# A change to a kernel

A Trainium2 kernel in Tile for eight cores. Each change is traced through the code before it is run; then its result is given, and at the end why.

## The inputs

From the reference program:

~~~python
kernel_name = 'mk_seq_preln_d2_jaxref_r8_0decce'
~~~

The reference program's inputs, by name, type and shape, before any split over the cores:

~~~text
L0_attn_x: bfloat16 [8, 512, 128]
L0_attn_w_qkv: bfloat16 [384, 128]
L0_attn_w_proj: bfloat16 [128, 128]
L0_attn_b_proj: bfloat16 [128]
L0_ffn_Wr: bfloat16 [128, 8]
L0_ffn_br: bfloat16 [8]
L0_ffn_W1: bfloat16 [8, 128, 128]
L0_ffn_b1: bfloat16 [8, 128]
L0_ffn_W2: bfloat16 [8, 128, 128]
L0_ffn_b2: bfloat16 [8, 128]
L1_attn_Wq: bfloat16 [128, 128]
L1_attn_bq: bfloat16 [128]
L1_attn_Wk: bfloat16 [128, 128]
L1_attn_bk: bfloat16 [128]
L1_attn_Wv: bfloat16 [128, 128]
L1_attn_bv: bfloat16 [128]
L1_attn_Wo: bfloat16 [128, 128]
L1_attn_bo: bfloat16 [128]
L1_ffn_w_gate: bfloat16 [352, 128]
L1_ffn_w_up: bfloat16 [352, 128]
L1_ffn_w_down: bfloat16 [128, 352]
~~~

## The kernel

This version passes the check below.

~~~python
import concourse.bass as bass
import concourse.tile as tile
from concourse import mybir
from concourse.masks import make_identity
from concourse.kernels.custom_comms.mesh import tile_mesh_allgather_device
F32 = mybir.dt.float32
BF = mybir.dt.bfloat16
F16 = mybir.dt.float16
I32 = mybir.dt.int32
ALU = mybir.AluOpType
ACTF = mybir.ActivationFunctionType
AX = mybir.AxisListType
P = 128
NT = 4
H = 16
HD = 8
E = 8
CAP = 512.0
EPS = 1e-5
FFI = 352
ICH = [(0, 128), (128, 128), (256, 96)]
BIG = 1.0e30
XBIAS = 11.0
CMARGIN = 1.007
WARM_OFF = -2000
DEN_MIN = 1.0e-4
MAGIC = 1.5 * 2.0**22
ALL = [list(range(8))]
def input_shard_spec():
    c = ("core_a", "core_b", "hbm")
    return {"L0_attn_x": (c, None, None), "L1_ffn_w_gate": (c, None), "L1_ffn_w_up": (c, None), "L1_ffn_w_down": (c, None)}
class Named:
    def __init__(self, pool):
        self.pool, self.tiles = pool, {}
    def tile(self, shape, dt, name):
        if name not in self.tiles:
            self.tiles[name] = self.pool.tile(shape, dt, name=name)
        return self.tiles[name]
def bcast_rows(ap, n):
    return ap.unsqueeze(0).to_broadcast([n, ap.shape[0]]) if hasattr(ap, "to_broadcast") else ap
def kernel(tc, ins, outs):
    nc = tc.nc
    out = outs[0]
    V, S, G, T = nc.vector, nc.scalar, nc.gpsimd, nc.tensor
    from contextlib import ExitStack
    es = ExitStack()
    with es:
        cst = Named(es.enter_context(tc.sbuf_pool(name="cst", bufs=1)))
        wk = es.enter_context(tc.sbuf_pool(name="wk", bufs=2))
        pp = es.enter_context(tc.sbuf_pool(name="pp", bufs=4))
        k3s = es.enter_context(tc.sbuf_pool(name="k3s", bufs=4))
        psS = es.enter_context(tc.psum_pool(name="psS", bufs=2))
        psO = es.enter_context(tc.psum_pool(name="psO", bufs=1))
        psM = es.enter_context(tc.psum_pool(name="psM", bufs=2))
        psA = es.enter_context(tc.psum_pool(name="psA", bufs=1))
        tail = [False]
        def mtile(shape, dt=F32, early=False):
            if tail[0]:
                return psS.tile(shape, dt, name="s", tag="s")
            if early:
                return psA.tile(shape, dt, name="early", tag="early")
            return psM.tile(shape, dt, name="misc", tag="misc")
        dm = [None]
        def warm(gate, n=1):
            if dm[0] is None:
                return
            w = gate.bitcast(BF)[:, 1:2] if gate.dtype == F32 else gate[:, 0:1]
            with tc.high_priority(offset=WARM_OFF):
                for _ in range(n):
                    T.matmul(dm[0][0:1], lhsT=w, rhs=wT[:, 0:4, :], start=True, stop=True)
        x_bf = cst.tile([P, NT, P], BF, name="x_bf")
        nc.sync.dma_start(out=x_bf[:], in_=ins["L0_attn_x"][0].rearrange("(p t) c -> p t c", t=NT))
        wqkv = cst.tile([P, 3, P], BF, name="wqkv")
        nc.scalar.dma_start(out=wqkv[:], in_=ins["L0_attn_w_qkv"][:, :].rearrange("(k p) c -> p k c", p=P))
        def load_w(name, eng):
            t = cst.tile([P, P], BF, name="w_" + name)
            eng.dma_start(out=t[:], in_=ins[name][:, :])
            return t
        def bc_load(name, n, eng):
            t = cst.tile([P, n], BF, name="b_" + name)
            src = ins[name][:].unsqueeze(0).broadcast_to([P, n])
            eng.dma_start(out=t[:], in_=src)
            return t
        def col_load(name, eng):
            t = cst.tile([P, 1], BF, name="c_" + name)
            eng.dma_start(out=t[:], in_=ins[name][:].unsqueeze(1))
            return t
        wproj = load_w("L0_attn_w_proj", nc.sync)
        bproj = bc_load("L0_attn_b_proj", P, nc.sync)
        wr_bf = cst.tile([P, E], BF, name="wr_bf")
        nc.sync.dma_start(out=wr_bf[:], in_=ins["L0_ffn_Wr"][:, :])
        br_bc = bc_load("L0_ffn_br", E, nc.sync)
        w1 = cst.tile([P, E, P], BF, name="w1")
        nc.sync.dma_start(out=w1[:], in_=ins["L0_ffn_W1"][:, :, :].rearrange("e d f -> d e f"))
        w2 = cst.tile([P, E, P], BF, name="w2")
        nc.sync.dma_start(out=w2[:], in_=ins["L0_ffn_W2"][:, :, :].rearrange("e f d -> f e d"))
        b2pad = cst.tile([P, P], BF, name="b2pad")
        b1m = cst.tile([P, E, P], BF, name="b1m")
        b1t = cst.tile([2 * E, P], BF, name="b1t")
        nc.sync.dma_start(out=b1t[0:E, :], in_=ins["L0_ffn_b1"][:, :])
        nc.sync.dma_start(out=b1t[E : 2 * E, :], in_=ins["L0_ffn_b1"][:, :])
        wa = [load_w("L1_attn_" + n, nc.sync) for n in ("Wq", "Wk", "Wv", "Wo")]
        bv = bc_load("L1_attn_bv", P, nc.sync)
        bcol, bcols = [], []
        for i, n in enumerate(("L1_attn_bk", "L1_attn_bq")):
            tb = col_load(n, nc.sync)
            tf = cst.tile([P, 1], F32, name="bcol%d" % i)
            bcols.append((tf, tb))
            bcol.append(tf)
        bo = bc_load("L1_attn_bo", P, nc.sync)
        wgu = cst.tile([P, P], BF, name="wgu")
        wdn = cst.tile([16, FFI], BF, name="wdn")
        def load_ffn():
            G.tensor_scalar(wgu[:], q3[:, 3, 0:P], 0.0, None, op0=ALU.mult)
            G.tensor_scalar(wdn[:], q3[0:16, 3, 0:FFI], 0.0, None, op0=ALU.mult)
            for i, n in enumerate(("L1_ffn_w_gate", "L1_ffn_w_up")):
                nc.sync.dma_start(out=wgu[44 * i : 44 * i + 44, :], in_=ins[n][:, :])
            nc.sync.dma_start(out=wdn[:], in_=ins["L1_ffn_w_down"][:, :])
        def zero(eng, ap):
            ap = ap.bitcast(F32)
            if eng is S:
                S.activation(ap, zero1[:].broadcast_to([P, ap.shape[1]]), ACTF.Copy)
            else:
                eng.memset(ap, 0.0)
        S.preload_act_table_set("natural_log_exp_and_others")
        vaug = cst.tile([P, NT, H, 2 * HD + 1], BF, name="vaug")
        kz = cst.tile([P, H, NT * P], BF, name="kz")
        kzf = kz[:].rearrange("p h n -> p (h n)")
        ones_bf = cst.tile([P, P], BF, name="ones_bf")
        V.memset(ones_bf[:], 1.0)
        idb = cst.tile([P, P], BF, name="idb")
        V.memset(idb[:], 0.0)
        make_identity(nc, idb[:], nomemset=True)
        zero1 = cst.tile([P, 1], F32, name="zero1")
        V.memset(zero1[:], 0.0)
        onesf = cst.tile([P, P], F32, name="onesf")
        V.memset(onesf[:], 1.0)
        idf = cst.tile([P, P], F32, name="idf")
        G.tensor_copy(idf[:], idb[:])
        for g, eng in ((0, V), (1, S), (2, S)):
            zero(eng, kzf[:, g * 2048 : (g + 1) * 2048])
        hm = cst.tile([P, P], BF, name="hm")
        V.memset(hm[:], 0.0)
        hmf = cst.tile([P, H], F32, name="hmf")
        G.affine_select(hmf[:], onesf[:, 0:H], pattern=[[-HD, H]], compare_op=ALU.is_ge, fill=0.0, base=0, channel_multiplier=1)
        G.affine_select(hm[:, 0:H], hmf[:], pattern=[[HD, H]], compare_op=ALU.is_ge, fill=0.0, base=HD - 1, channel_multiplier=-1)
        rep = []
        for i, slots in enumerate(((0, 3, 2), (1, 2, 1), (0, 2, 1), (2, 3, 1))):
            r_ = cst.tile([P, 4, P], BF, name="rep%d" % i)
            zero(G, r_[:].rearrange("p g k -> p (g k)"))
            rv = r_[:].rearrange("p g (j r d) -> p (g j) r d", j=4, d=HD)
            nrep = len(range(*slots))
            V.tensor_copy(rv[:, :, slots[0] : slots[1] : slots[2], :], idb[:].rearrange("p (h d) -> p h d", d=HD).unsqueeze(2).broadcast_to([P, H, nrep, HD]))
            rep.append(r_)
        tmp4 = cst.tile([P, 4], F32, name="tmp4")
        one24 = cst.tile([P, 1], F32, name="one24")
        G.affine_select(tmp4[:], onesf[:, 0:4], pattern=[[-32, 4]], compare_op=ALU.is_equal, fill=0.0, base=-24, channel_multiplier=1)
        V.tensor_reduce(one24[:, 0:1], tmp4[:], axis=AX.X, op=ALU.add)
        cb = cst.tile([P, NT * P], BF, name="cb")
        zero(G, cb[:])
        sel = cst.tile([P, 2, 4, 4, 32], BF, name="sel")
        svs = []
        for i, sc_ in enumerate((HD**0.5, 128.0**0.5)):
            sv = cst.tile([P, 16], F32, name="sv%d" % i)
            V.memset(sv[:], -sc_)
            svs.append(sv)
        def build_sel(i):
            zero(G, sel[:, i].rearrange("p g j r -> p (g j r)"))
            G.affine_select(sel[:, i, :, :, 24], svs[i][:].rearrange("p (g j) -> p g j", g=4), pattern=[[-4, 4], [-1, 4]], compare_op=ALU.is_equal, fill=0.0, base=0, channel_multiplier=1)
        build_sel(0)
        zero(G, kzf[:, 3 * 2048 : 4 * 2048])
        V.memset(vaug[:, :, :, 2 * HD], 1.0)
        epsm = cst.tile([P, NT], F32, name="epsm")
        V.memset(epsm[:], -0.5)
        half = cst.tile([P, 1], F32, name="half")
        V.memset(half[:], 0.5)
        ohg = cst.tile([P, NT, P], BF, name="ohg")
        def transpose_w(src_ap, dst_ap, rows, eng):
            ps = mtile([P, P], BF)
            T.transpose(ps[: src_ap.shape[1], :rows], src_ap, idb[:rows, :rows])
            if eng is S:
                S.copy(dst_ap, ps[: src_ap.shape[1], :rows])
            else:
                eng.tensor_copy(dst_ap, ps[: src_ap.shape[1], :rows])
        wT = cst.tile([P, 8, P], BF, name="wT")
        for i in range(3):
            transpose_w(wqkv[:, i, :], wT[:, i, :], P, V if i != 1 else S)
        def late_constants():
            V.memset(ohg[:], 0.0)
            G.tensor_copy(wr[:], wr_bf[:])
            G.iota(revi[:], pattern=[[0, NT], [-1, E]], base=E, channel_multiplier=0, allow_small_or_imprecise_dtypes=True)
            zero(G, b2pad[:])
            nc.sync.dma_start(out=b2pad[0:E, :], in_=ins["L0_ffn_b2"][:, :])
            nc.sync.dma_start(out=b2pad[E : 2 * E, :], in_=ins["L0_ffn_b2"][:, :])
            G.tensor_copy(wpf[:, 0, :], wT[:, 3, :])
            zero(G, b1m[:].rearrange("p e f -> p (e f)"))
            G.tensor_copy(b1b[:], b1t[:].unsqueeze(1).broadcast_to([2 * E, E, P]))
            G.affine_select(b1m[0 : 2 * E, :, :], b1b[:], pattern=[[-1, E], [0, P]], compare_op=ALU.is_equal, fill=0.0, base=-E, channel_multiplier=1)
            G.affine_select(b1m[0:E, :, :], b1b[0:E], pattern=[[-1, E], [0, P]], compare_op=ALU.is_equal, fill=-BIG, base=0, channel_multiplier=1)
            G.tensor_copy(idh[:], idb[:])
            G.affine_select(tri_s[:], ones_bf[:], pattern=[[1, P]], compare_op=ALU.is_gt, fill=0.0, base=0, channel_multiplier=-1)
            G.affine_select(tri_i[:], ones_bf[:], pattern=[[1, P]], compare_op=ALU.is_ge, fill=0.0, base=0, channel_multiplier=-1)
            G.affine_select(rm[:], onesf[0:1, 0:1].unsqueeze(2).unsqueeze(3).broadcast_to([1, 8, 8, E]), pattern=[[1, 8], [-1, 8], [0, E]], compare_op=ALU.is_gt, fill=0.0, base=0, channel_multiplier=0)
            G.tensor_copy(rmm[:], rm[:, bass.ds(pid, 1), :, :].rearrange("p a b c -> p (a b) c"))
            build_sel(1)
            for tf, tb in bcols:
                G.tensor_copy(tf[:], tb[:])
        wr = cst.tile([P, E], F32, name="wr")
        revi = cst.tile([P, NT, E], F32, name="revi")
        b1b = cst.tile([2 * E, E, P], BF, name="b1b")
        idh = cst.tile([P, P], F16, name="idh")
        tri_s = cst.tile([P, P], BF, name="tri_s")
        tri_i = cst.tile([P, P], BF, name="tri_i")
        rm = cst.tile([1, 8, 8, E], F32, name="rm")
        rmm = cst.tile([1, 8, E], F32, name="rmm")
        wpf = cst.tile([P, 2, P], F32, name="wpf")
        pid = nc.gpsimd.partition_id()
        def layernorm(xin, dst, ts, act=False, tag=""):
            n = len(ts)
            st = wk.tile([P, NT, 6], F32, name="st" + tag)
            mv = wk.tile([P, NT, 2], F32, name="mv" + tag)
            ve = wk.tile([P, NT], F32, name="ve" + tag)
            rs = wk.tile([P, NT], F32, name="rs" + tag)
            for i, t in enumerate(ts):
                V.bn_stats(st[:, i, :], xin[:, t, :])
                V.bn_aggr(mv[:, i, :], st[:, i, :])
            if act:
                S.activation(ve[:, 0:n], mv[:, 0:n, 1], ACTF.Ln, bias=EPS)
                S.activation(rs[:, 0:n], ve[:, 0:n], ACTF.Exp, scale=-0.5)
            else:
                V.tensor_scalar(ve[:, 0:n], mv[:, 0:n, 1], EPS, None, op0=ALU.add)
                G.tensor_tensor(rs[:, 0:n], ve[:, 0:n], epsm[:, 0:n], op=ALU.pow)
            for i, t in enumerate(ts):
                V.tensor_scalar(dst[:, t, :], xin[:, t, :], mv[:, i, 0:1], rs[:, i : i + 1], op0=ALU.subtract, op1=ALU.mult)
        def xT_split(xn, xTh, xTl, ts):
            ps = mtile([P, NT, P], early=True)
            n = len(ts)
            for i, t in enumerate(ts):
                T.transpose(ps[:, i, :], xn[:, t, :], idf[:])
            src = ps[:, 0:n, :].rearrange("p a b -> p (a b)")
            sl = slice(ts[0] * P, (ts[-1] + 1) * P)
            S.copy(xTh[:, sl], src)
            V.tensor_tensor(xTl[:, sl], src, xTh[:, sl], op=ALU.subtract)
        def split(src, hi, lo, eng=None):
            if eng is S:
                S.copy(hi, src)
            else:
                V.tensor_copy(hi, src)
            V.tensor_tensor(lo, src, hi, op=ALU.subtract)
        q3 = cst.tile([P, 4, NT * P], BF, name="q3")
        fillers, late_fillers = [], []
        def attention(layer, xT, parts, wrow, wkey, wv, bval, bc, scale, post, safe, before_last=lambda: None, after_start=lambda: None):
            xTh, xTl = xT
            hi = [cst.tile([P, NT * P], BF, name="hi%d%d" % (layer, i)) for i in range(2)]
            lo = [cst.tile([P, NT * P], BF, name="lo%d%d" % (layer, i)) for i in range(2)]
            sq = [cst.tile([P, NT * P], BF, name="sq%d%d" % (layer, i)) for i in range(2)]
            pn = [psS.tile([P, 2, NT * P], F32, name="s", tag="s") for i in range(2)]
            k2p = wk.tile([H, 2], F32, name="k2p")
            for n, (c0, c1, feed) in enumerate(parts):
                feed()
                sl = slice(c0, c1)
                pc = [mtile([P, NT * P]) for i in range(2)]
                pv_ = [t[:, 0 : c1 - c0] for t in pc]
                for i, w in enumerate((wkey, wrow)):
                    T.matmul(pv_[i], lhsT=w, rhs=xTh[:, sl], start=True, stop=False)
                for i, w in enumerate((wkey, wrow)):
                    T.matmul(pv_[i], lhsT=w, rhs=xTl[:, sl], start=False, stop=True)
                for i in range(2):
                    bias = {} if bc is None else {"bias": bc[1 - i][:, 0:1]}
                    S.activation(sq[i][:, sl], pv_[i], ACTF.Square, **bias)
                    warm(sq[i][:, sl], 1)
                    T.matmul(pn[i][:, 0, sl], lhsT=hm[:], rhs=sq[i][:, sl], start=True, stop=True)
                for i in range(2):
                    if bc is None:
                        if i == 1:
                            S.copy(hi[i][:, sl], pv_[i])
                        else:
                            V.tensor_copy(hi[i][:, sl], pv_[i])
                        V.tensor_tensor(lo[i][:, sl], pv_[i], hi[i][:, sl], op=ALU.subtract)
                    else:
                        b_ = bc[1 - i][:, 0:1]
                        if i == 1:
                            S.activation(hi[i][:, sl], pv_[i], ACTF.Identity, bias=b_)
                        else:
                            V.tensor_scalar(hi[i][:, sl], pv_[i], b_, None, op0=ALU.add)
                        V.scalar_tensor_tensor(lo[i][:, sl], pv_[i], b_, hi[i][:, sl], op0=ALU.add, op1=ALU.subtract)
                    if i == 0:
                        V.tensor_reduce(k2p[:, n : n + 1], pn[0][0:H, 0, sl], axis=AX.X, op=ALU.max)
            k2 = wk.tile([H, 1], F32, name="k2")
            km_ = k2p[:, 0:1]
            if len(parts) == 2:
                V.tensor_tensor(k2[:], k2p[:, 0:1], k2p[:, 1:2], op=ALU.max)
                km_ = k2[:]
            V.tensor_scalar(k2[:], km_, (scale * CMARGIN) ** 2, 1e-12, op0=ALU.mult, op1=ALU.add)
            cl = wk.tile([H, NT * P], F32, name="cl")
            warm(lo[0][:, parts[-1][0] :], 1)
            S.activation(cl[:], pn[1][0:H, 0, :], ACTF.Ln, scale=k2[:, 0:1], bias=1e-12)
            dm[0] = None
            S.activation(cb[0:H, :], cl[:], ACTF.Exp, scale=0.5)
            if layer:
                tw = wk.tile([1, 1], F32, name="tw")
                S.activation(tw[:], cb[0:1, 0:1], ACTF.Tanh)
            def prep_k(g):
                ps = mtile([P, NT * P])
                T.matmul(ps[:], lhsT=rep[2][:, g, :], rhs=hi[0][:], start=True, stop=False)
                T.matmul(ps[:], lhsT=rep[3][:, g, :], rhs=lo[0][:], start=False, stop=True)
                k3 = k3s.tile([P, NT * P], BF, name="k3")
                V.tensor_scalar(k3[:], ps[:], one24[:, 0:1], None, op0=ALU.add)
                for j in range(4):
                    dst, src = kz[32 * j : 32 * j + 32, 4 * g + j, :], k3[32 * j : 32 * j + 32, :]
                    if g == 3:
                        nc.sync.dma_start(out=dst, in_=src)
                    elif g == 2 and j >= 2:
                        G.tensor_copy(dst, src)
                    else:
                        V.tensor_copy(dst, src)
            def prep_q(g):
                ps = mtile([P, NT * P])
                T.matmul(ps[:], lhsT=rep[0][:, g, :], rhs=hi[1][:], start=True, stop=False)
                T.matmul(ps[:], lhsT=rep[1][:, g, :], rhs=lo[1][:], start=False, stop=False)
                T.matmul(ps[:], lhsT=sel[:, layer, g, :, :].rearrange("p j r -> p (j r)"), rhs=cb[:], start=False, stop=True)
                copy(V if layer and g == 0 else S, q3[:, g, :], ps[:])
            prep_k(0)
            prep_q(0)
            psv = mtile([P, NT, P], early=True)
            for t in range(NT):
                T.matmul(psv[:, t, :], lhsT=xTh[:, t * P : (t + 1) * P], rhs=wv, start=True, stop=False)
                T.matmul(psv[:, t, :], lhsT=xTl[:, t * P : (t + 1) * P], rhs=wv, start=False, stop=True)
            vsrc = psv[:].rearrange("p t (h d) -> p (t h) d", h=H)
            va = vaug[:].rearrange("p t h d -> p (t h) d")
            if bval is not None:
                vf = wk.tile([P, NT, P], F32, name="vf")
                V.tensor_tensor(vf[:], psv[:], bval[:].unsqueeze(1).broadcast_to([P, NT, P]), op=ALU.add)
                vsrc = vf[:].rearrange("p t (h d) -> p (t h) d", h=H)
            split(vsrc, va[:, :, 0:HD], va[:, :, HD : 2 * HD])
            dns = cst.tile([P, NT, H], F32, name="dns%d" % layer)
            if safe:
                after_start()
                for g in range(1, 4):
                    prep_k(g)
                    prep_q(g)
                for nb in range(NT):
                    exact_block(nb, scale, dns, post)
                return
            after_start()
            items = [(nb, hp) for nb in range(NT) for hp in range(H // 2)]
            O = {}
            def emit_s(nb, hp):
                s = psS.tile([P, 2, NT, P], F32, name="s")
                p = pp.tile([P, 2, NT, P], F16, name="p")
                with tc.high_priority(offset=1000000) if layer + nb + hp == 1 and layer else tc.high_priority():
                    for j in range(2):
                        h = hp * 2 + j
                        for mt in range(NT):
                            T.matmul(s[:, j, mt, :], lhsT=kz[:, h, mt * P : (mt + 1) * P], rhs=q3[:, h // 4, nb * P : (nb + 1) * P], start=True, stop=True)
                S.activation(p[:], s[:], ACTF.Exp, scale=scale, bias=XBIAS)
                return p
            def emit_pv(nb, hp, p):
                if hp == 0:
                    O[nb] = psO.tile([P, H, 2 * HD + 1], F32, name="o")
                for j in range(2):
                    h = hp * 2 + j
                    for mt in range(NT):
                        T.matmul(O[nb][:, h, :], lhsT=p[:, j, mt, :], rhs=vaug[:, mt, h, :], start=(mt == 0), stop=(mt == NT - 1))
            def block_done(nb):
                a = wk.tile([P, H, HD], F32, name="a")
                att_norm(O[nb], dns[:, nb, :], a)
                return a
            prev = None
            for k, it in enumerate(items):
                p = emit_s(*it)
                if k == 0:
                    prep_k(1)
                if k < 3:
                    prep_q(k + 1)
                if k < 2:
                    prep_k(k + 2)
                if prev is not None:
                    emit_pv(*prev)
                    if prev[1] == H // 2 - 1:
                        with tc.high_priority():
                            a = block_done(prev[0])
                        post(prev[0], a)
                if k >= 3 and fillers:
                    fillers.pop(0)()
                if k >= 22 and late_fillers:
                    late_fillers.pop(0)()
                prev = (*it, p)
            emit_pv(*prev)
            if layer == 0:
                with tc.high_priority():
                    a = block_done(NT - 1)
            before_last()
            tail[0] = True
            if layer == 0:
                dm[0] = psO.tile([P, 4, P], F32, name="o", tag="o")
                post(NT - 1, a)
            else:
                with tc.high_priority():
                    a = block_done(NT - 1)
                    dm[0] = psO.tile([P, 4, P], F32, name="o", tag="o")
                    post(NT - 1, a)
                    dm[0] = None
            tail[0] = False
        def exact_block(nb, scale, dns, post):
            ob = psO.tile([P, H, 2 * HD + 1], F32, name="o")
            for h in range(H):
                s_ = psM.tile([P, NT * P], F32, name="misc", tag="misc")
                T.matmul(s_[:], lhsT=q3[:, h // 4, nb * P : (nb + 1) * P], rhs=kz[:, h, :], start=True, stop=True)
                rmx = wk.tile([P, 1], F32, name="rmx")
                V.tensor_reduce(rmx[:], s_[:], axis=AX.X, op=ALU.max)
                V.tensor_scalar(rmx[:], rmx[:], -scale, None, op0=ALU.mult)
                pe = wk.tile([P, NT, P], F16, name="pe")
                S.activation(pe[:].rearrange("p a b -> p (a b)"), s_[:], ACTF.Exp, scale=scale, bias=rmx[:, 0:1])
                pt = psS.tile([P, NT, P], F16, name="s", tag="s")
                for mt in range(NT):
                    T.transpose(pt[:, mt, :], pe[:, mt, :], idh[:])
                ptb = wk.tile([P, NT, P], F16, name="ptb")
                V.tensor_copy(ptb[:], pt[:])
                for mt in range(NT):
                    T.matmul(ob[:, h, :], lhsT=ptb[:, mt, :], rhs=vaug[:, mt, h, :], start=(mt == 0), stop=(mt == NT - 1))
            a = wk.tile([P, H, HD], F32, name="a")
            att_norm(ob, dns[:, nb, :], a)
            post(nb, a)
        def copy(eng, dst, src):
            (S.copy if eng is S else eng.tensor_copy)(dst, src)
        def att_norm(o, dn, a):
            rec = wk.tile([P, H], F32, name="rec")
            u = wk.tile([P, H, HD], F32, name="u")
            with tc.high_priority():
                V.tensor_scalar(dn, o[:, :, 2 * HD], 1e-20, None, op0=ALU.max)
                V.tensor_reduce(u[:], o[:, :, 0 : 2 * HD].rearrange("p h (r d) -> p h d r", r=2), axis=AX.X, op=ALU.add)
            V.reciprocal(rec[:], dn)
            V.tensor_tensor(a[:], u[:], rec[:].unsqueeze(2).broadcast_to([P, H, HD]), op=ALU.mult)
        def att_proj(a, wp32, eng=V):
            ps = mtile([P, P], early=True)
            T.transpose(ps[:], a[:].rearrange("p h d -> p (h d)"), idf[:])
            aT = wk.tile([P, P], F32, name="aT")
            copy(eng, aT[:], ps[:])
            pj = mtile([P, P], early=True)
            T.matmul(pj[:], lhsT=aT[:], rhs=wp32, start=True, stop=True)
            return pj
        xn0 = cst.tile([P, NT, P], F32, name="xn0")
        layernorm(x_bf, xn0, range(NT), act=True)
        xT0 = [cst.tile([P, NT * P], BF, name="xT0%d" % i) for i in range(2)]
        xT_split(xn0, xT0[0], xT0[1], list(range(NT)))
        xres0 = cst.tile([P, NT, P], F32, name="xres0")
        G.tensor_tensor(xres0[:], x_bf[:], bproj[:].unsqueeze(1).broadcast_to([P, NT, P]), op=ALU.add)
        x1 = cst.tile([P, NT, P], F32, name="x1")
        xn1 = cst.tile([P, NT, P], F32, name="xn1")
        oh = cst.tile([P, NT, E], BF, name="oh")
        ysb = cst.tile([P, NT, P], F32, name="ysb")
        x1o = cst.tile([P, NT, P], F32, name="x1o")
        xdn = cst.tile([P, NT - 1, P], F32, name="xdn")
        def post0(nb, a):
            xres, x1b, xnb, ohb, ohgb, yb = (t[:, nb, :] for t in (xres0, x1, xn1, oh, ohg, ysb))
            first = ExitStack()
            first.enter_context(tc.high_priority())
            pj = att_proj(a, wpf[:, 0, :])
            V.tensor_tensor(x1b, pj[:], xres, op=ALU.add)
            lw = warm if nb == NT - 1 else (lambda g, n=1: None)
            layernorm(x1b.unsqueeze(1), xnb.unsqueeze(1), [0])
            pt = mtile([P, P], early=True)
            T.transpose(pt[:], xnb, idf[:])
            xTf = wk.tile([P, P], F32, name="xTf")
            xTb = wk.tile([P, 2, P], BF, name="xTb")
            V.tensor_copy(xTf[:], pt[:])
            (S.copy if nb == NT - 1 else G.tensor_copy)(xTb[:, 0, :], xTf[:])
            G.tensor_tensor(xTb[:, 1, :], xTf[:], xTb[:, 0, :], op=ALU.subtract)
            pl = mtile([P, E], early=True)
            T.matmul(pl[:], lhsT=xTf[:], rhs=wr[:], start=True, stop=True)
            lg = wk.tile([P, E], F32, name="lg")
            V.tensor_tensor(lg[:], pl[:], br_bc[:], op=ALU.add)
            lw(lg[:], 2)
            mx = wk.tile([P, 1], F32, name="mx")
            V.tensor_reduce(mx[:], lg[:], axis=AX.X, op=ALU.max)
            nmx = wk.tile([P, 1], F32, name="nmx")
            V.tensor_scalar(nmx[:], mx[:], -1.0, None, op0=ALU.mult)
            el = wk.tile([P, E], F32, name="el")
            ssum = wk.tile([P, 1], F32, name="ssum")
            S.activation(el[:], lg[:], ACTF.Exp, bias=nmx[:, 0:1], accum_out=ssum[:])
            key = wk.tile([P, E], F32, name="key")
            V.scalar_tensor_tensor(key[:], lg[:], mx[:, 0:1], revi[:, 0, :], op0=ALU.is_equal, op1=ALU.mult)
            km = wk.tile([P, 1], F32, name="km")
            V.tensor_reduce(km[:], key[:], axis=AX.X, op=ALU.max)
            V.tensor_scalar(ohb, key[:], km[:, 0:1], None, op0=ALU.is_equal)
            if nb == NT - 1:
                exchange()
            first.close()
            V.tensor_scalar(ohgb[:, 0:E], ohb, ssum[:, 0:1], None, op0=ALU.mult)
            V.scalar_tensor_tensor(ohgb[:, E : 2 * E], ohb, ssum[:, 0:1], ohgb[:, 0:E], op0=ALU.mult, op1=ALU.subtract)
            g2 = wk.tile([P, 1], F32, name="g2")
            g1 = wk.tile([P, 1], F32, name="g1")
            V.reciprocal(g1[:], ssum[:])
            V.tensor_tensor(g2[:], g1[:], g1[:], op=ALU.mult)
            pg = mtile([P, P], BF)
            T.transpose(pg[:], ohgb, idb[:])
            ogT = wk.tile([P, P], BF, name="ogT")
            V.tensor_copy(ogT[:], pg[:])
            hsb = wk.tile([P, 2, E, P], BF, name="hsb")
            for half in range(2):
                ph = mtile([P, 4, P])
                for j in range(4):
                    e = half * 4 + j
                    T.matmul(ph[:, j, :], lhsT=w1[:, e, :], rhs=xTb[:, 0, :], start=True, stop=False)
                    T.matmul(ph[:, j, :], lhsT=w1[:, e, :], rhs=xTb[:, 1, :], start=False, stop=False)
                    T.matmul(ph[:, j, :], lhsT=b1m[:, e, :], rhs=ogT[:], start=False, stop=True)
                hs = slice(half * 4, half * 4 + 4)
                S.activation(hsb[:, 0, hs, :], ph[:], ACTF.Relu)
                V.scalar_tensor_tensor(hsb[:, 1, hs, :], ph[:], 0.0, hsb[:, 0, hs, :], op0=ALU.max, op1=ALU.subtract)
            py = mtile([P, P])
            T.matmul(py[:], lhsT=ogT[:], rhs=b2pad[:], start=True, stop=False)
            for i in range(2):
                for e in range(E):
                    T.matmul(py[:], lhsT=hsb[:, i, e, :], rhs=w2[:, e, :], start=False, stop=(i == 1 and e == E - 1))
            V.tensor_scalar(yb, py[:], g2[:, 0:1], None, op0=ALU.mult)
            G.tensor_tensor(x1o[:, nb, :], x1b, bo[:], op=ALU.add)
            if nb < NT - 1:
                xy = wk.tile([P, P], F32, name="xy")
                xa = wk.tile([P, P], F32, name="xa")
                V.scalar_tensor_tensor(xy[:], py[:], g2[:, 0:1], x1b, op0=ALU.mult, op1=ALU.add)
                layernorm(xy[:].unsqueeze(1), xa[:].unsqueeze(1), [0], tag="y")
                G.tensor_tensor(xdn[:, nb, :], xa[:], xnb, op=ALU.subtract)
        transpose_w(wproj[:], wT[:, 3, :], P, V)
        late_constants()
        fillers.append(load_ffn)
        for i in range(4):
            fillers.append(lambda i=i: transpose_w(wa[i][:], wT[:, 4 + i, :], P, V))
        fillers.append(lambda: G.tensor_copy(wpf[:, 1, :], wT[:, 7, :]))
        def fp4(src3, dst3, nblk, rows, pool, tag, X, Y, floor=1e-12, osc=None, lw=lambda g, n=1: None):
            am = pool.tile([P, nblk], F32, name=tag + "am")
            sc = pool.tile([P, nblk], F32, name=tag + "sc")
            iv = pool.tile([P, nblk], F32, name=tag + "iv")
            a = pool.tile([P, nblk, 16], F32, name=tag + "a")
            e = pool.tile([P, nblk, 16], F32, name=tag + "e")
            r = slice(0, rows)
            V.tensor_reduce(am[r], src3, axis=AX.X, op=ALU.max, apply_absolute_value=True)
            lw(am[r])
            V.tensor_scalar(sc[r], am[r], 1.0 / 6.0, floor, op0=ALU.mult, op1=ALU.max)
            V.reciprocal(iv[r], sc[r])
            V.scalar_tensor_tensor(a[r], src3, 1.0 - 2.0**-20, iv[r].unsqueeze(2).broadcast_to([rows, nblk, 16]), op0=ALU.mult, op1=ALU.mult)
            af = a[:].rearrange("p b k -> p (b k)")
            lw(iv[r])
            ef = e[:].rearrange("p b k -> p (b k)")
            V.tensor_scalar(ef[r].bitcast(I32), af[r].bitcast(I32), 0x7F800000, None, op0=ALU.bitwise_and)
            V.tensor_scalar(ef[r], ef[r], 1.0, MAGIC, op0=ALU.max, op1=ALU.mult)
            if osc is not None:
                V.tensor_scalar(sc[r], sc[r], osc, 1e-12, op0=ALU.mult, op1=ALU.mult)
            lw(ef[r])
            Y.tensor_tensor(af[r], ef[r], af[r], op=ALU.add)
            Y.tensor_tensor(af[r], af[r], ef[r], op=ALU.subtract)
            X.tensor_tensor(dst3, a[r], sc[r].unsqueeze(2).broadcast_to([rows, nblk, 16]), op=ALU.mult)
        GU, DN = 88, 48
        snd = cst.tile([P, 2 * GU + 2 * DN], BF, name="snd")
        wall = cst.tile([P, 8, 2 * GU + 2 * DN], BF, name="wall")
        wq_ = [cst.tile([P, P], F32, name="wguq"), cst.tile([16, FFI], F32, name="wdnq")]
        whl = [cst.tile([P, 2, P], BF, name="whl0"), cst.tile([P, 2, FFI], BF, name="whl1")]
        zero(G, whl[1][:].rearrange("p a b -> p (a b)"))
        def quant_w(i):
            src, rows, nblk = ((wgu, P, 8), (wdn, 16, 22))[i]
            fp4(src[:].rearrange("p (b s) -> p b s", s=16), wq_[i][:].rearrange("p (b s) -> p b s", s=16), nblk, rows, cst, "qw%d" % i, G, G)
        def split_w(i):
            rows = (P, 16)[i]
            split(wq_[i][:], whl[i][:rows, 0, :], whl[i][:rows, 1, :])
        def transpose_gu():
            zero(V, snd[:])
            ps = mtile([P, 2, P], BF, early=True)
            for i in range(2):
                T.transpose(ps[:, i, :], whl[0][:, i, :], idb[:])
            V.tensor_copy(snd[:, 0 : 2 * GU].rearrange("p (a b) -> p a b", a=2), ps[:, :, 0:GU])
        def transpose_dn():
            ps = mtile([P, 2, 3, P], BF, early=True)
            for i in range(2):
                for k, (o0, n) in enumerate(ICH):
                    T.transpose(ps[:n, i, k, :], whl[1][:, i, o0 : o0 + n], idb[:])
            dst = snd[:, 2 * GU :].rearrange("p (a k b) -> p a k b", a=2, k=3)
            V.tensor_copy(dst[:, :, 0:2, :], ps[:, :, 0:2, 0:16])
            V.tensor_copy(dst[0:96, :, 2, :], ps[0:96, :, 2, 0:16])
        def gather_w():
            tile_mesh_allgather_device(tc, wall[:], snd[:], "R p f -> S p R f", replica_groups=ALL)
        for i in range(2):
            fillers.append(lambda i=i: quant_w(i))
            fillers.append(lambda i=i: split_w(i))
        late_fillers += [transpose_gu, transpose_dn, gather_w]
        def w_gu(i, hl):
            return wall[:, :, hl * GU + 44 * i : hl * GU + 44 * i + 44]
        def w_dn(k, n, hl):
            return wall[:n, :, 2 * GU + hl * DN + 16 * k : 2 * GU + hl * DN + 16 * k + 16]
        cnt = cst.tile([1, E], F32, name="cnt")
        call = cst.tile([1, 8, E], F32, name="call")
        def exchange():
            pcn = mtile([P, E], early=True)
            for t in range(NT):
                T.matmul(pcn[:], lhsT=ones_bf[:], rhs=oh[:, t, :], start=(t == 0), stop=(t == NT - 1))
            V.tensor_copy(cnt[:], pcn[0:1, :])
            tile_mesh_allgather_device(tc, call[:], cnt[:], "R p f -> S p R f", replica_groups=ALL)
        keep_t = [None]
        x2 = cst.tile([P, NT, P], F32, name="x2")
        xn2 = cst.tile([P, NT, P], F32, name="xn2")
        xT2 = [cst.tile([P, NT * P], BF, name="xT2%d" % i) for i in range(2)]
        def feed2():
            t = NT - 1
            V.scalar_tensor_tensor(x2[:, t, :], ysb[:, t, :], keep_t[0][:, t : t + 1], x1[:, t, :], op0=ALU.mult, op1=ALU.add)
            layernorm(x2, xn2, [t], act=True)
            for t in range(NT - 1):
                V.scalar_tensor_tensor(xn2[:, t, :], xdn[:, t, :], keep_t[0][:, t : t + 1], xn1[:, t, :], op0=ALU.mult, op1=ALU.add)
            xT_split(xn2, xT2[0], xT2[1], list(range(NT)))
        def residual2():
            for t in range(NT):
                V.scalar_tensor_tensor(xres2[:, t, :], ysb[:, t, :], keep_t[0][:, t : t + 1], x1o[:, t, :], op0=ALU.mult, op1=ALU.add)
        xres2 = cst.tile([P, NT, P], F32, name="xres2")
        x3 = cst.tile([P, NT, P], F32, name="x3")
        res = cst.tile([P, NT, P], BF, name="res")
        def post1(nb, a):
            xres, x3b, rb = (t[:, nb, :] for t in (xres2, x3, res))
            pj = att_proj(a, wpf[:, 1, :], S if nb == NT - 1 else V)
            V.tensor_tensor(x3b, pj[:], xres, op=ALU.add)
            if 0 < nb < NT - 1:
                down_prev(nb == NT - 2)
            lw = warm if nb == NT - 1 else (lambda g, n=1: None)
            st = wk.tile([P, 6], F32, name="st3")
            mv = wk.tile([P, 2], F32, name="mv3")
            sd = wk.tile([P, 4], F32, name="sd3")
            d = wk.tile([P, P], F32, name="d3")
            V.bn_stats(st[:], x3b)
            V.bn_aggr(mv[:], st[:])
            V.tensor_scalar(sd[:, 0:1], mv[:, 1:2], EPS, 1e-24, op0=ALU.add, op1=ALU.mult)
            G.tensor_tensor(sd[:, 2:3], sd[:, 0:1], half[:], op=ALU.pow)
            G.tensor_tensor(sd[:, 3:4], sd[:, 0:1], epsm[:, 0:1], op=ALU.pow)
            V.tensor_scalar(d[:], x3b, mv[:, 0:1], None, op0=ALU.subtract)
            lw(d[:])
            xq = wk.tile([P, P], F16, name="xq")
            if nb == NT - 1:
                after_denominators()
            fp4(d[:].rearrange("p (b s) -> p b s", s=16), xq[:].rearrange("p (b s) -> p b s", s=16), 8, P, wk, "qx", V if nb == NT - 1 else G, V if nb != 2 else G, floor=sd[:, 2:3], osc=sd[:, 3:4], lw=lw)
            if nb == NT - 1:
                flush()
                send(0)
            ps = mtile([P, P], F16)
            T.transpose(ps[:], xq[:], idh[:])
            xqT = wk.tile([P, P], F16, name="xqT")
            copy(S if nb >= NT - 2 else V, xqT[:], ps[:])
            pgt = mtile([P, FFI])
            for i in range(2):
                T.matmul(pgt[:].rearrange("p (r j) -> p r j", r=8), lhsT=xqT[:], rhs=w_gu(0, i), start=(i == 0), stop=(i == 1))
            pup = mtile([P, FFI])
            for i in range(2):
                T.matmul(pup[:].rearrange("p (r j) -> p r j", r=8), lhsT=xqT[:], rhs=w_gu(1, i), start=(i == 0), stop=(i == 1))
            th = wk.tile([P, FFI], F32, name="th")
            S.activation(th[:], pgt[:], ACTF.Tanh, scale=0.5)
            gu = wk.tile([P, FFI], F32, name="gu")
            lw(th[:])
            V.scalar_tensor_tensor(gu[:], th[:], 1.0, pgt[:], op0=ALU.add, op1=ALU.mult)
            lw(gu[:])
            hh = wk.tile([P, FFI], F32, name="hh")
            V.scalar_tensor_tensor(hh[:], pup[:], 0.5, gu[:], op0=ALU.mult, op1=ALU.mult)
            lw(hh[:], 2)
            hq = wk.tile([P, FFI], BF, name="hq")
            fp4(hh[:].rearrange("p (b s) -> p b s", s=16), hq[:].rearrange("p (b s) -> p b s", s=16), 22, P, wk, "qh", V if nb == NT - 1 else G, V if nb != 2 else G, lw=lw)
            if nb == NT - 1:
                flush()
                down(hq, x3b, rb, S)
                flush()
            else:
                pend.append((hq, x3b, rb))
        def send(i):
            sl = slice(i * 2 * P, (i + 1) * 2 * P)
            g = cst.tile([P, 8, 2 * P], BF, name="gat%d" % i)
            tile_mesh_allgather_device(tc, g[:], res[:].rearrange("p t c -> p (t c)")[:, sl], "R p f -> S p R f", replica_groups=ALL)
            nc.sync.dma_start(out=out[:, :, :].rearrange("r (p t) c -> p r (t c)", t=NT)[:, :, sl], in_=g[:])
        pend = []
        def down_prev(late=False):
            down(*pend.pop(), eng=S if late else V)
        def down(hq, x3b, rb, eng=V):
            pht = mtile([P, 3, P], BF, early=True)
            for k, (o0, n) in enumerate(ICH):
                T.transpose(pht[:n, k, :], hq[:, o0 : o0 + n], idb[:])
            hqT = wk.tile([P, 3, P], BF, name="hqT")
            copy(eng, hqT[:, 0:2, :], pht[:, 0:2, :])
            copy(eng, hqT[0:96, 2, :], pht[0:96, 2, :])
            pd = mtile([P, P], early=True)
            for k, (o0, n) in enumerate(ICH):
                for i in range(2):
                    T.matmul(pd[:].rearrange("p (r j) -> p r j", r=8), lhsT=hqT[:n, k, :], rhs=w_dn(k, n, i), start=(k == 0 and i == 0), stop=(k == 2 and i == 1))
            adds.append(lambda: V.tensor_tensor(rb, pd[:], x3b, op=ALU.add))
            if eng is V:
                flush()
        adds = []
        def flush():
            while adds:
                adds.pop(0)()
        def after_denominators():
            if checked:
                return
            dmin = wk.tile([P, 2], F32, name="dmin")
            for i in range(2):
                V.tensor_reduce(dmin[:, i : i + 1], cst.tiles["dns%d" % i][:].rearrange("p t h -> p (t h)"), axis=AX.X, op=ALU.min)
            bad = wk.tile([P, 2], BF, name="bad")
            V.tensor_scalar(bad[:], dmin[:], DEN_MIN, None, op0=ALU.is_lt)
            pbad = mtile([P, 2])
            T.matmul(pbad[:], lhsT=ones_bf[:], rhs=bad[:], start=True, stop=True)
            fl = cst.tile([1, 2], F32, name="fl")
            V.tensor_copy(fl[:], pbad[0:1, :])
            fall = cst.tile([1, 8, 2], F32, name="fall")
            tile_mesh_allgather_device(tc, fall[:], fl[:], "R p f -> S p R f", replica_groups=ALL)
            checked.append(fall)
        checked = []
        def run(safe):
            attention(0, xT0, [(0, NT * P, lambda: None)], wT[:, 0, :], wT[:, 1, :], wT[:, 2, :], None, None, HD**-0.5, post0, safe)
            while fillers + late_fillers:
                (fillers or late_fillers).pop(0)()
            wc = cst.tile([1, 8, E], F32, name="wc")
            V.tensor_tensor(wc[:], call[:], rmm[:], op=ALU.mult)
            bs = cst.tile([1, E], F32, name="bs")
            V.tensor_reduce(bs[:], wc[:].rearrange("p r e -> p e r"), axis=AX.X, op=ALU.add)
            bsb = cst.tile([P, NT, E], BF, name="bsb")
            ppos = mtile([P, NT, E])
            pb = mtile([P, E])
            T.matmul(pb[:], lhsT=onesf[0:1, :], rhs=bs[:], start=True, stop=True)
            base = cst.tile([P, E], F32, name="base")
            V.tensor_copy(base[:], pb[:])
            for t in range(NT):
                for u in range(NT):
                    T.matmul(ppos[:, t, :], lhsT=(tri_i if u <= t else tri_s)[:], rhs=oh[:, u, :], start=(u == 0), stop=(u == NT - 1))
            pos = cst.tile([P, NT, E], F32, name="pos")
            V.tensor_tensor(pos[:], ppos[:], base[:].unsqueeze(1).broadcast_to([P, NT, E]), op=ALU.add)
            V.tensor_tensor(pos[:], pos[:], oh[:], op=ALU.mult)
            keep = cst.tile([P, NT], F32, name="keep")
            V.tensor_reduce(keep[:], pos[:], axis=AX.X, op=ALU.add)
            V.tensor_scalar(keep[:], keep[:], CAP, None, op0=ALU.is_lt)
            warm(keep[:], 2)
            keep_t[0] = keep
            attention(1, xT2, [(0, NT * P, feed2)], wT[:, 5, :], wT[:, 4, :], wT[:, 6, :], bv, bcol, float(1.0 / (128.0**0.5)), post1, safe, lambda: down_prev(True), residual2)
            send(1)
        run(False)
        flag = cst.tile([1, 1], I32, name="flag")
        V.tensor_copy(flag[:], res[0:1, NT - 1, 0:1])
        V.tensor_reduce(flag[:], checked[0][:].rearrange("p r f -> p (r f)"), axis=AX.X, op=ALU.max)
        unsafe = nc.values_load(flag[0:1, 0:1], min_val=0, max_val=P)
        with tc.If(unsafe > 0):
            run(True)
~~~

## The check

Each version is built for the chip and then run in the instruction-level simulator with its race detector on. The run must end, and the outputs must be finite and agree with the reference within bounds. A version can fail by a data race, a semaphore race, a deadlock, NaN or inf, wrong values, a read of memory that it has not written, or a refusal by the build. The simulator fills memory that was never written with NaN and refuses most reads of bytes that still belong to an earlier tile. Tile gives a tile its slot at its first write; tiles of one tag take their slots in the order in which the code first writes them, while other ready work may be reordered; a deadlock over slots is found when the kernel is built.

## Change 1, to the kernel above

~~~diff
--- before.py
+++ after.py
@@ -549,7 +549,7 @@
             lw(ef[r])
             Y.tensor_tensor(af[r], ef[r], af[r], op=ALU.add)
             Y.tensor_tensor(af[r], af[r], ef[r], op=ALU.subtract)
-            X.tensor_tensor(dst3, a[r], sc[r].unsqueeze(2).broadcast_to([rows, nblk, 16]), op=ALU.mult)
+            return X.tensor_tensor(dst3, a[r], sc[r].unsqueeze(2).broadcast_to([rows, nblk, 16]), op=ALU.mult)
         GU, DN = 88, 48
         snd = cst.tile([P, 2 * GU + 2 * DN], BF, name="snd")
         wall = cst.tile([P, 8, 2 * GU + 2 * DN], BF, name="wall")
@@ -632,9 +632,9 @@
             xq = wk.tile([P, P], F16, name="xq")
             if nb == NT - 1:
                 after_denominators()
-            fp4(d[:].rearrange("p (b s) -> p b s", s=16), xq[:].rearrange("p (b s) -> p b s", s=16), 8, P, wk, "qx", V if nb == NT - 1 else G, V if nb != 2 else G, floor=sd[:, 2:3], osc=sd[:, 3:4], lw=lw)
+            fx = fp4(d[:].rearrange("p (b s) -> p b s", s=16), xq[:].rearrange("p (b s) -> p b s", s=16), 8, P, wk, "qx", V if nb == NT - 1 else G, V if nb != 2 else G, floor=sd[:, 2:3], osc=sd[:, 3:4], lw=lw)
             if nb == NT - 1:
-                flush()
+                flush(fx, 0 if mode[0] else 1)
                 send(0)
             ps = mtile([P, P], F16)
             T.transpose(ps[:], xq[:], idh[:])
@@ -656,9 +656,9 @@
             V.scalar_tensor_tensor(hh[:], pup[:], 0.5, gu[:], op0=ALU.mult, op1=ALU.mult)
             lw(hh[:], 2)
             hq = wk.tile([P, FFI], BF, name="hq")
-            fp4(hh[:].rearrange("p (b s) -> p b s", s=16), hq[:].rearrange("p (b s) -> p b s", s=16), 22, P, wk, "qh", V if nb == NT - 1 else G, V if nb != 2 else G, lw=lw)
+            fh = fp4(hh[:].rearrange("p (b s) -> p b s", s=16), hq[:].rearrange("p (b s) -> p b s", s=16), 22, P, wk, "qh", V if nb == NT - 1 else G, V if nb != 2 else G, lw=lw)
             if nb == NT - 1:
-                flush()
+                flush(fh)
                 down(hq, x3b, rb, S)
                 flush()
             else:
@@ -683,12 +683,16 @@
                 for i in range(2):
                     T.matmul(pd[:].rearrange("p (r j) -> p r j", r=8), lhsT=hqT[:n, k, :], rhs=w_dn(k, n, i), start=(k == 0 and i == 0), stop=(k == 2 and i == 1))
             adds.append(lambda: V.tensor_tensor(rb, pd[:], x3b, op=ALU.add))
-            if eng is V:
+            if eng is V or mode[0]:
                 flush()
         adds = []
-        def flush():
-            while adds:
-                adds.pop(0)()
+        mode = [False]
+        def flush(after=None, keep=0):
+            while len(adds) > keep:
+                add = adds.pop(0)()
+                if after is not None:
+                    order = mybir.DependencyInfo(mybir.DependencyClass.NoSync, mybir.DependencyReason.DATA)
+                    tc.add_manual_dep(add.ins, after.ins.name, order, reason="a gap in the DVE's queue")
         def after_denominators():
             if checked:
                 return
@@ -706,6 +710,7 @@
             checked.append(fall)
         checked = []
         def run(safe):
+            mode[0] = safe
             attention(0, xT0, [(0, NT * P, lambda: None)], wT[:, 0, :], wT[:, 1, :], wT[:, 2, :], None, None, HD**-0.5, post0, safe)
             while fillers + late_fillers:
                 (fillers or late_fillers).pop(0)()
~~~

### Trace

1. The hunks in order.
 - `fp4` returns its last instruction, the `X.tensor_tensor` that writes `dst3`. No buffer changes.
 - `post1`, first `fp4`: the result is kept as `fx`. For `nb == NT - 1`, `flush()` becomes `flush(fx, 0 if mode[0] else 1)`, before `send(0)`. It touches `res`, the `pd` tiles (PSUM pool `psA`, tag `early`, one buffer) and `x3`.
 - `post1`, second `fp4`: the result is kept as `fh`, and `flush(fh)` comes before the last `down`.
 - `down`: `if eng is V or mode[0]: flush()`.
 - `flush` takes `after` and `keep`, and adds a NoSync edge from each add to `after`. `mode` is new.
 - `run` sets `mode[0] = safe`.

2. Names and return values. `mode` and `flush` are bound in `kernel` before `run(False)` calls anything, so the closures in `post1`, `down` and `run` find them. `adds.append(lambda: V.tensor_tensor(...))` returns the instruction object, and so does `fp4`. `add.ins` and `after.ins.name` match the call form `tc.add_manual_dep(from_inst, to_inst.name, ...)`, and `mybir` is imported. That the builder's return has an `ins` field is not printed here, so it is left open at low weight.

3. Direction and engine of the edge. `issue_after(ins)` is described as an edge to `ins` from each instruction the block traces on `ins`'s engine, so `from` is the dependent: the add follows `fx` or `fh`. The add is on V. At `nb == 3`, `fp4` is given `X = V` for both calls, so `fx` and `fh` are V instructions too. A NoSync edge needs only queue order, and both ends are on one queue. The add does not read the result of either instruction, so no data is carried by that edge.

4. Contents of `adds`, with `safe` False.
 - `post1(0)`: `pend = [0]`.
 - `post1(1)`: `down_prev(False)` runs block 0 with `eng` V, so `flush()` emits add0 at once with `after=None`. Then `pend = [1]`.
 - `post1(2)`: `down_prev(True)` runs block 1 with `eng` S, so `adds = [add1]`. Then `pend = [2]`.
 - `before_last()`: `down_prev(True)` runs block 2, so `adds = [add1, add2]`.
 - `post1(3)`: `flush(fx, 1)` loops while `len(adds) > 1`, so it emits add1 and keeps add2. `flush(fh)` emits add2. `down(hq, x3b, rb, S)` appends add3, and the plain `flush()` emits it.

5. Does `send(0)` read a half of `res` that is still unwritten? Its slice is `0 : 2*P` of the `(t c)` row, that is t = 0 and 1. add0 and add1 are both traced before it. `send(1)` reads t = 2 and 3, after add2 and add3. The first read of `res[:, 2]` comes after `flush(fh)`. Closed by `keep=1`, which leaves exactly the add that belongs to the second half.

6. Lifetime of `pd` and the one-slot tag. In block 1's `down`, `mtile(..., early=True)` runs with `tail[0]` False, so pht1 and pd1 use `psA` with `bufs=1`. Block 2's pht2 and pd2 are traced in `before_last()`, still before `tail[0] = True`, so they use the same slot. The first write of pht2 therefore waits for pd1's release, which waits for add1. add1 now waits for `fx`. Does `fx` need pht2, pd2 or anything behind them?

7. Predecessors of `fx`. `d` comes from x3[:, 3], which comes from `att_proj(a, ...)`. That runs after `tail[0] = True`, so its two `mtile` calls take `psS`, tag `s`, two buffers, and not `early`. `a` comes from `block_done(3)`, which reads O[3] in `psO`. The `lw` matmuls write `dm[0]`, tag `o`, which waits only for O[3] to be read by `att_norm`. `sd[:, 2:3]` and `sd[:, 3:4]` come from G on block 3's statistics. `pbad` in `after_denominators` is also tag `s`. No predecessor uses `early`. So the order fx, add1, pht2, pd2 has no cycle.

8. The same question for `fh` and add2. add2 needs pd2, which needs hqT2, pht2 and add1. `fh` needs pgt and pup (tag `s`), `xqT`, `wall` and `hh`, none of them from block 2's `down`. The tag `s` order in the tail is ps, pj, pbad, the `xq` transpose, pgt, pup, pht3, pd3. With two slots, pgt and pup live together and are freed by `gu` and `hh`; pht3 and pd3 follow. add2 does not hold an `s` slot.

9. SBUF pool tiles with two buffers. hq3 is the fourth `hq`, and its write waits for hq1, whose last readers are pht1's transposes. Those precede pd1 and so do not wait for add1. hq2 is read by the delayed pht2, but it holds the other slot. hqT3 waits for hqT1, read by pd1's matmuls; hqT2 takes hqT0's slot. `x3` and `res` are single tiles with separate columns per block. No loop runs back to add1.

10. Tensor queue order. pht2 is traced before block 3's transposes but must be placed after `fx`. If the tensor instructions had to be issued in traced order, block 3's transposes would sit behind pht2 and the build would stop. But the order kept is per tag: pht2 is tag `early`, block 3's are tag `s`, and the scheduler may move other ready work ahead. `with tc.high_priority():` also surrounds `block_done` and `post` for block 3, so those are preferred. This is the narrowest place in the change.

11. Bank and race check. The `has_written` state of pd1 is not disturbed, because pht2 cannot enter its bank before add1 has read it: the slot release gives a real wait, separate from the NoSync edge. The Trainium skill's PSUM page warns of two engines on one bank and quadrant at once; Tile serialises such pairs, and the delayed add keeps the same operands (one PSUM input, one SBUF input, BF output in SBUF), which are legal for the Vector engine.

12. The safe branch. `mode[0]` is True while `run(True)` is traced. `down` flushes immediately, so add1 is emitted before `post1(3)`. This matters because `tail[0]` stays False there, and `att_proj` for block 3 takes the `early` slot; an add tied to `fx` would have closed a cycle. With `adds` empty, `flush(fx, 0)` and `flush(fh)` do nothing, so no edge is made inside the `If` block. `exact_block` returns without `before_last()`, so block 2's `down` is missing there. That gap is in the earlier text too, and lies behind `unsafe > 0`.

13. Weighing. The riskiest new access is the longer hold of pd1 in the single `early` slot while pht2 waits for it. It is closed by `if tail[0]: return psS.tile(...)`, which keeps everything before `fx` out of that slot. What remains is the scheduler's freedom in step 10 and the unprinted `ins` field in step 2. No value changes: the same adds run on the same operands, only later. The forecast is that the version passes, with a build-time deadlock as the likeliest alternative.

Verdict before the run: it passes the check (chance of passing: 83 in 100).

### Result

The version passed the check.

## Why change 1 passed

A near version deadlocked:

~~~text
concourse.bass_interp.DeadlockException: Deadlock detected!
Tile early_6030 (needed by I-6031, InstMatmult from kernel.py::437) is waiting for a slot of tag 'early' (without tag= or offset=, a tile's tag is its name) of pool 'psA' (bufs=1); all of that tag's slots are held by early_5670.
If the tiles on a line above must be live at the same time, raise bufs= for their tag or give some of them another tag.
Core 0, ins I-6033, InstTensorCopy from kernel.py::426 deadlocked waiting for instruction I-6031, InstMatmult from kernel.py::437 to complete in instruction I-6033
[cut]
~~~

From that version to this one:

~~~diff
--- before.py
+++ after.py
@@ -635,5 +635,5 @@
             fx = fp4(d[:].rearrange("p (b s) -> p b s", s=16), xq[:].rearrange("p (b s) -> p b s", s=16), 8, P, wk, "qx", V if nb == NT - 1 else G, V if nb != 2 else G, floor=sd[:, 2:3], osc=sd[:, 3:4], lw=lw)
             if nb == NT - 1:
-                flush(fx)
+                flush(fx, 0 if mode[0] else 1)
                 send(0)
             ps = mtile([P, P], F16)
@@ -684,9 +684,10 @@
                     T.matmul(pd[:].rearrange("p (r j) -> p r j", r=8), lhsT=hqT[:n, k, :], rhs=w_dn(k, n, i), start=(k == 0 and i == 0), stop=(k == 2 and i == 1))
             adds.append(lambda: V.tensor_tensor(rb, pd[:], x3b, op=ALU.add))
-            if eng is V:
+            if eng is V or mode[0]:
                 flush()
         adds = []
-        def flush(after=None):
-            while adds:
+        mode = [False]
+        def flush(after=None, keep=0):
+            while len(adds) > keep:
                 add = adds.pop(0)()
                 if after is not None:
@@ -710,4 +711,5 @@
         checked = []
         def run(safe):
+            mode[0] = safe
             attention(0, xT0, [(0, NT * P, lambda: None)], wT[:, 0, :], wT[:, 1, :], wT[:, 2, :], None, None, HD**-0.5, post0, safe)
             while fillers + late_fillers:
~~~

The place most likely to break was the fallback `run(True)`. There `attention` returns after the `exact_block` calls, before `tail[0] = True`, so block 3's `att_proj` takes its PSUM tile from tag 'early' of `psA` (bufs=1).

In the near version `down_prev(True)` in `post1(2)` queued block 1's add without emitting it, because `eng` is S. That add is what releases block 1's `pd`. It was later emitted with an edge that puts it behind `fx`, and `fx` needs `d`, `x3b` and block 3's `att_proj`. That transpose needs the slot `pd` holds, so the cycle closes.

The message fits: early_6030 waits for the slot held by early_5670, likely block 1's `pd`. By line count, kernel.py::437 is the transpose in `att_proj`, and 426 the body of `copy`, which waits for I-6031.

The passing version emits the add inside `down` by `if eng is V or mode[0]:`, with `mode[0] = safe` set in `run`, so no edge to `fx` is made there. On the normal path block 3 uses tag 's' through `if tail[0]:`. The kernel before the change had the late flush but no edge, so its add was free to go earlier. The rule, one slot released only by its tile's last access, here a read, comes from the code and the message.

On a chip. No chip run of this version is shown, and a pass in the simulator leaves that open.

The trace in hindsight. The forecast was right. Step 12 decided it: "an add tied to `fx` would have closed a cycle" is the near version's deadlock.

Step 7 is false in "No predecessor uses `early`": `O[3]` reads `vaug`, which comes from `psv`, and `xT_split` also takes `early`. Those tiles precede block 1's `pht`, so the conclusion stands. Step 12 is loose in "`exact_block` returns without `before_last()`": the `return` that skips `before_last()` is in `attention`. Step 13 credits `tail[0]`, which covers only the normal path. Its "only later" is false in the fallback, where block 1's add is now traced earlier, inside `down`.

Step 2 left the `ins` field open, and step 3 inferred the edge's direction from `issue_after`; the build settles the field, and the near deadlock supports the direction. Step 10's scheduler doubt is settled too. Block 2's missing `down` in the fallback is in both kernels; no run shown says whether that branch was executed.

To carry over. When an ordering edge delays the last reader of a one-slot PSUM tile, check on every traced path, including a fallback inside an If, whether the edge's target needs the next tile of that tag.
